# A change to a kernel

A Trainium2 kernel in raw Bass. Each change is traced through the code before it is run; then its result is given, and at the end why.

## The inputs

From the reference program:

~~~python
kernel_name = 'mk_perceiver_d2_seqx_r4_950e23'
~~~

The reference program's inputs, by name, type and shape:

~~~text
x: float32 [8, 64, 512]
ctx_512: float32 [8, 1601, 128]
L0_xattn_Wq: float32 [512, 512]
L0_xattn_Wkv_expand: float32 [1024, 128]
L0_xattn_Wout: float32 [512, 512]
L0_attn_w_qkv: float32 [512, 1536]
L0_attn_w_proj: float32 [512, 512]
L0_ffn_Wg: float32 [2, 512, 8]
L0_ffn_bg: float32 [2, 8]
L0_ffn_Wup: float32 [6, 512, 256]
L0_ffn_bup: float32 [6, 256]
L0_ffn_Wsw: float32 [6, 256, 256]
L0_ffn_bsw: float32 [6, 256]
L0_ffn_Wdn: float32 [6, 256, 512]
L0_ffn_bdn: float32 [6, 512]
L0_ffn_Wsu: float32 [512, 512]
L0_ffn_bsu: float32 [512]
L0_ffn_Wsa: float32 [256, 256]
L0_ffn_bsa: float32 [256]
L0_ffn_Wsd: float32 [512, 512]
L0_ffn_bsd: float32 [512]
L1_xattn_Wq: float32 [2048, 512]
L1_xattn_w_kc_q: float32 [16, 128, 384]
L1_xattn_w_kc_kv: float32 [16, 128, 128]
L1_xattn_W_qr: float32 [16, 384, 64]
L1_xattn_W_kr: float32 [16, 128, 64]
L1_xattn_Wo: float32 [512, 2048]
L1_attn_W_in: float32 [4384, 512]
L1_attn_conv_w: float32 [2304, 4]
L1_attn_conv_b: float32 [2304]
L1_attn_dt_bias: float32 [32]
L1_attn_A_log: float32 [32]
L1_attn_D_param: float32 [32]
L1_attn_norm_w: float32 [2048]
L1_attn_W_out: float32 [512, 2048]
L1_ffn_gate_w: float32 [512, 8]
L1_ffn_Wg: float32 [8, 512, 256]
L1_ffn_Wu: float32 [8, 512, 256]
L1_ffn_Wd: float32 [8, 256, 512]
L1_ffn_A: float32 [8, 512, 16]
L1_ffn_B: float32 [8, 16, 512]
~~~

## The kernel

This version passes the check below. Parts that the changes do not touch are left out, as marked.

~~~python
from contextlib import ExitStack
import numpy as np
import concourse.bass as bass
from concourse import mybir
F32 = mybir.dt.float32
F32R = mybir.dt.float32r
BF16 = mybir.dt.bfloat16
ALU = mybir.AluOpType
ACT = mybir.ActivationFunctionType
AX_X = mybir.AxisListType.X
P = 128
B, S, H = 8, 64, 512
T = B * S
FT = H // P
G = T // P
CTX, CD = 1601, 128
NH, HD = 16, 32
HPT = P // HD
# ... lines 19 to 23 left out
QT = XQ // P
KT = 13
LASTK = CTX - (KT - 1) * P
MH, MP, MN = 32, 64, 128
INNER = MH * MP
IT = INNER // P
CONV_K = 4
LORA = 16
MASKED = -1e30
CHUNK = 8 * P
# ... lines 34 to 40 stand in the diff
             ("D3", (P,), 1), ("D3", (5 * P, 5 * P), 7), ("D3", (5 * P, 4 * P), 1),
             ("E", (CHUNK,), 1), ("E", (CHUNK, CHUNK), IT // 2), ("E", (CHUNK, CHUNK), 4),
             ("F", (half,) + (CHUNK,) * 5 + (half,), 1), ("F", (CHUNK,) * 6, 3), ("F", (CHUNK,), 1)]
    return plan
def plan_starts():
    starts, n = {}, 0
    for stage, widths, reps in stream_plan():
        starts.setdefault(stage, n)
# ... lines 49 to 52 left out
    at, found = 0, {}
# ... lines 54 to 61 left out
SMALLS, SMALL_COLS = offsets([
# ... lines 63 to 65 left out
def shape_constants():
# ... lines 67 to 74 left out
    rope = np.zeros((P, P), np.float32)
# ... lines 76 to 81 left out
    def angles(n, dim):
        exponent = (np.arange(0, dim, 2, dtype=np.float32) / np.float32(dim)).astype(np.float64)
        inv = np.float32(1.0) / (10000.0 ** exponent).astype(np.float32)
# ... lines 85 to 91 left out
    tiles = lambda a: a.reshape(QT, P, S).transpose(1, 0, 2)
# ... lines 93 to 106 left out
def lay_out(i):
    def tile(w, k, m):
        return w[k * P:(k + 1) * P, m * P:(m + 1) * P]
    def rows(a):
        return np.concatenate([a, np.zeros((P - a.shape[0], a.shape[1]), a.dtype)]) if a.shape[0] < P else a
    chunks = []
    def chunk(*tiles):
        chunks.append(np.concatenate(tiles, axis=1))
    wq, wkv, wo = i["L0_xattn_Wq"].T, i["L0_xattn_Wkv_expand"].T, i["L0_xattn_Wout"].T
    chunk(*[tile(wkv, 0, FT + m) for m in range(FT)], *[tile(wkv, 0, m) for m in range(FT)])
    for f in range(FT):
        chunk(*[tile(wq, k, f) for k in range(FT)])
    def projection(w):
        for m in range(0, FT, 2):
# ... lines 121 to 131 stand in the diff
        for m in tiles:
            chunk(*[tile(w, k, o + m) for k in range(FT)])
    def sw_c(e):
        w = i["L0_ffn_Wsw"][e] if e < GATED else i["L0_ffn_Wsa"]
        chunk(*[tile(w, k, m) for m in range(2) for k in range(2)])
    def down_c(e):
        w = i["L0_ffn_Wdn"][e] if e < GATED else i["L0_ffn_Wsd"][(e - GATED) * FF:(e - GATED + 1) * FF]
        for m in range(0, FT, 2):
            chunk(*[tile(w, k, n) for n in (m, m + 1) for k in range(2)])
    for _ in range(2):
# ... lines 142 to 223 left out
    tiles = np.concatenate([ctx, np.zeros((B, KT * P - CTX, CD), np.float32)], axis=1)
# ... lines 225 to 230 left out
def perceiver_stack(nc, x_in, ctx_first, ctx_in, weights, small_in, constants_in, rope_k_in, x_out):
    starts = plan_starts()
    last_stage = LAST_STAGE
    with ExitStack() as held:
        def sb(name, shape, dt=F32, scope=None):
            return (scope or held).enter_context(nc.sbuf_tensor(name, shape, dt))
        def sem(name):
            return held.enter_context(nc.semaphore(name))
# ... lines 239 to 248 left out
        psum = held.enter_context(nc.psum_tensor("psum", [P, 8, 512], F32))
        def bank(k):
            return psum[:, k, :]
        def by_batch(ap):
            return ap.rearrange("p (b s) -> p b s", s=S)
        def by_parity(ap, odd):
            return ap.rearrange("p (g e s) -> p g e s", e=2, s=S)[:, :, odd, :]
        def over_batches(ap):
            return ap.unsqueeze(1).broadcast_to([P, B, S])
        def constant(name, rows=P):
            first, width = CONSTANTS[name]
            return const[0:rows, first:first + width]
        def small_at(name, rows=P):
# ... lines 262 to 264 left out
        xn = sb("xn", [P, 2, FT, T], F32R, ln_scope)
# ... lines 266 to 268 left out
        with ExitStack() as scope:
# ... lines 270 to 272 left out
            mask_b = sb("mask_b", [P, 4, S], BF16, scope)
            q_raw = sb("q_raw", [P, T], F32, scope)
# ... lines 275 to 287 stand in the diff
            gate_s = sb("gate_s", [P, 8, G, NE], F32, scope)
            pairs_s = sb("pairs_s", [P, 2, G, NE, NE], F32, scope)
# ... lines 290 to 354 left out
        chunk_split = sem("chunk_split")
        pool_started = sem("pool_started")
        chunk_used = sem("chunk_used")
# ... lines 358 to 362 left out
        stored = sem("stored")
        v_done, keys_done = sem("v_done"), sem("keys_done")
# ... lines 365 to 371 stand in the diff
        logits, logits_in = sem("logits"), sem("logits_in")
        gated, gate_exp = sem("gated"), sem("gate_exp")
# ... lines 374 to 382 left out
        mixed_out = sem("mixed_out")
        second_in, second_high, second_low = sem("second_in"), sem("second_high"), sem("second_low")
# ... lines 385 to 390 stand in the diff
        q_lat, q_lat_in = sem("q_lat"), sem("q_lat_in")
        tables_in, ctx_loaded = sem("tables_in"), sem("ctx_loaded")
# ... lines 393 to 426 left out
        def run_region(eng, region, step):
            _, n0, at0, widths, reps = region
# ... lines 429 to 458 left out
        def weight(slot, part, t, rows=P):
            return wpair[0:rows, slot, part, t * P:(t + 1) * P]
        @block.sync
        def _(sp):
# ... lines 463 to 471 left out
            for region in REGIONS:
                if region[1] == starts["D1"] + 2:
                    stage, n0, at0, widths, reps = region
# ... lines 475 to 487 left out
                if region[0] == "A":
                    _, n0, at0, widths, _ = region
# ... lines 490 to 506 left out
        def _(pool):
# ... lines 508 to 547 left out
            def decays_low(i):
# ... lines 549 to 552 left out
                for half in range(2):
                    pool.tensor_tensor(decay_in[:, i % 2, 1, 2 * half:2 * half + 2, :, :], upto,
                                       a_low[:, 2 * half:2 * half + 2, 4 * i:4 * i + 4].unsqueeze(3)
                                       .broadcast_to([P, 2, 4, S]), ALU.mult).then_inc(decay_low, 1)
# ... lines 557 to 566 left out
            for region in REGIONS:
# ... lines 568 to 571 left out
                if region[0] == "E" and region[1] == starts["E"] + 1:
                    _, n0, at0, widths, reps = region
# ... lines 574 to 589 left out
                _, n0, at0, widths, reps = region
# ... lines 591 to 603 left out
                with pool.Fori(1, B // 2) as i:
                    for j in range(2):
                        whole(context_steps(2 * i + j, j, True))
        CB, DB, EB, FB = starts["C"], starts["D1"], starts["E"], starts["F"]
        D3B = starts["D3"]
        BB = starts["B"]
        A_OUT, B_OUT, E_OUT = 1 + FT, BB + 2 + 2 * FT, EB + 1 + IT
        SPREAD_0 = (0, GATED, 2 * GATED)
        GATE_STEPS = (15, 15, 19)
# ... lines 613 to 619 stand in the diff
            base = CB + C_CHUNKS * p
            return base + (m if e == 0 else 3 + m if e == 1 else 5 + 2 * m if e == 2 else 5 * e - 4 + m)
# ... lines 622 to 626 left out
        def turned_batch(i, k, last):
            return 2 * i + 1 if k < 3 else 2 * i + 2 if k in (4, 5, 6) and not last else None
# ... lines 629 to 647 left out
        def _(pe):
            def product(out, w, act, start=False, stop=False):
                pe.matmul(out, w(0), act(0), start=start, stop=False)
                pe.matmul(out, w(0), act(1), start=False, stop=False)
                return pe.matmul(out, w(1), act(0), start=False, stop=stop)
            def tokens(pair, k):
                return lambda part: pair[:, part, k, :]
            def tile_of(slot, t):
                return lambda part: weight(slot, part, t)
            def chunk_ready(n):
                pe.wait_ge(chunk_split, n + 1)
# ... lines 659 to 667 left out
            def square_sums(k, half, pair):
                pe.wait_ge(ln_squared, 4 * k + 2 * half + pair + 1)
# ... lines 670 to 683 left out
            def normal_ready(k, half, f):
                pe.wait_ge(ln_low, 8 * k + 4 * half + f + 1)
            def half_tokens(half, f):
                return lambda part: xn[:, part, f, HALVES[half]]
            def normal_tiles(k, tiles):
                for half in range(2):
                    for f in range(FT):
                        normal_ready(k, half, f)
                        for out, weights_of, signal in tiles:
                            mm = product(out[:, HALVES[half]], weights_of(f), half_tokens(half, f),
                                         start=f == 0, stop=f == FT - 1)
                            if half and f == FT - 1:
                                mm.then_inc(signal, 1)
            def slot_tile(slot, first_tile):
                return lambda f: tile_of(slot, first_tile + f)
            def wide(slot, first_tile, act, out, kts=FT, close=True):
                for k in range(kts):
                    mm = product(out, tile_of(slot, first_tile + k), tokens(act, k),
                                 start=k == 0, stop=close and k == kts - 1)
                return mm
            def attention_scores(u, masked):
                pe.wait_ge(q_in, u + 1)
                if masked:
                    pe.wait_ge(setup, 6)
# ... lines 708 to 713 stand in the diff
                    pe.matmul(bank(3 + h)[:, 0:4 * S], ident_b[:, :], mask_b[:, :, :].rearrange("p c k -> p (c k)"),
                              start=True, stop=False)
                for c in range(4):
                    for half in range(2):
                        tokens_b = slice((4 * half + c) * S, (4 * half + c + 1) * S)
                        for h in range(HPT):
                            rows = slice(h * HD, (h + 1) * HD)
                            mm = pe.matmul(bank(3 + h)[half * S:(half + 1) * S, c * S:(c + 1) * S], q_t[rows, tokens_b],
                                           k_t[rows, u if masked else 0, tokens_b], start=not masked,
                                           stop=not masked or c == 3)
# ... lines 724 to 775 stand in the diff
                for g in range(G):
                    all_values(0, g, lambda part, k: first_pair[:, part, :], 1).then_inc(v_done, 1)
                for m in range(FT):
                    if m < 2:
                        pe.wait_ge(ln_log, m + 1)
                    product(bank(4 + m), tile_of(0, FT + m), lambda part: first_pair[:, part, :],
                            start=True, stop=True).then_inc(keys_done if m < FT - 1 else chunk_used, 1)
            def project(n, slot, k_bank):
                chunk_ready(n)
                return wide(slot, 0, xn, bank(k_bank)).then_inc(chunk_used, 1)
            layer_norm(0, 0, context_products)
            pe.wait_ge(v_in, 4)
            chunk_ready(1)
# ... lines 789 to 842 stand in the diff
                    mm = product(bank(4)[0:NE, :], gate_tile(p)(k), tokens(xn, k), start=k == 0, stop=k == FT - 1)
# ... lines 844 to 846 left out
            def turn_logits(p):
                pe.wait_ge(logits_in, p + 1)
                for g in range(G):
                    mm = pe.transpose(bank(4)[:, g * NE:(g + 1) * NE], logit_rows[:, g * P:(g + 1) * P],
                                      constant("ident", NE)[:, 0:NE])
# ... lines 852 to 861 left out
            def two_tiles(n, slot, act, first_bank, signal, kts=FT):
                chunk_ready(n)
                wide(slot, 0, act, bank(first_bank), kts).then_inc(signal, 1)
                wide(slot, kts, act, bank(first_bank + 1), kts).then_inc(chunk_used, 1)
# ... lines 866 to 958 left out
            if runs("D"):
# ... lines 960 to 1016 left out
                def turn_keys(b, part, k_bank):
                    if part == 0:
                        pe.wait_ge(kv_step, 3 * b + 3)
                    for k in range(*KEY_TILES[part]):
                        rows = P if k < KT - 1 else LASTK
# ... lines 1022 to 1037 left out
                def turn_exp(i, k, q, k_bank):
                    if q == 0:
                        pe.wait_ge(exp_done, 6 * (8 * i + k) + 9)
                    for t in range(2 * q, min(2 * q + 2, KT)):
                        rows = P if t < KT - 1 else LASTK
# ... lines 1043 to 1047 left out
                def add_values(i, k, q):
# ... lines 1049 to 1058 left out
                    for t in range(2 * q, min(2 * q + 2, KT)):
                        rows = P if t < KT - 1 else LASTK
# ... lines 1061 to 1137 left out
                def latent_head(h, j):
                    slot = (D3B + j) % 2
# ... lines 1140 to 1146 left out
            if runs("E"):
# ... lines 1148 to 1196 left out
                def mamba_outputs(i):
                    pe.wait_ge(mixed, 2 * i + 2)
                    pe.wait_ge(xdt_ready, 2 * i + 2)
                    for m in range(2):
                        for g in range(G):
                            for hh in range(2):
                                for half in range(2):
                                    rows = slice(half * S, (half + 1) * S)
# ... lines 1205 to 1247 left out
            if runs("F"):
# ... lines 1249 to 1256 left out
                wide(FB % 2, 0, xn, bank(2)).then_inc(second, 1)
                turn_logits(2)
                wide(FB % 2, FT, xn, bank(3)).then_inc(chunk_used, 1)
# ... lines 1260 to 1270 left out
                wide(FB % 2, 0, xn, bank(2)).then_inc(second, 1)
# ... lines 1272 to 1274 left out
                wide(FB % 2, FT, xn, bank(3)).then_inc(chunk_used, 1)
# ... lines 1276 to 1297 left out
        def _(act):
            def layer_norm(k):
                def squares(half, pair):
                    act.wait_ge(ln_centred, 4 * k + 2 * half + pair + 1)
                    act.activation(sq[:, 2 * pair:2 * pair + 2, HALVES[half]], xc[:, 2 * pair:2 * pair + 2, HALVES[half]],
                                   ACT.Square).then_inc(ln_squared, 1)
                def deviation(half):
# ... lines 1305 to 1309 left out
                    act.activation(rstd[:, cols], rstd[:, cols], ACT.Exp, scale=-0.5).then_inc(ln_rstd, 1)
                def high(half, f):
                    act.wait_ge(ln_normal, 8 * k + 4 * half + f + 1)
                    act.copy(xn[:, 0, f, HALVES[half]], xc[:, f, HALVES[half]]).then_inc(ln_high, 1)
# ... lines 1314 to 1320 left out
                for f in range(1, FT):
                    high(0, f)
# ... lines 1323 to 1380 stand in the diff
                    act.copy(wide_w[:, e, :], bank(banks[e])).then_inc(spread_in, 1)
            def logits_copy(p):
                act.wait_ge(logits, p + 1)
                act.copy(logit_rows, bank(4)[0:NE, :]).then_inc(logits_in, 1)
            def gate_exps(p):
                act.wait_ge(gate_step, GATE_0[p] + 3)
                act.activation(gate_s[:, 2, :, :], gate_s[:, 1, :, :], ACT.Exp).then_inc(gate_exp, 1)
# ... lines 1388 to 1402 left out
            def middle_high(p, e):
# ... lines 1404 to 1407 left out
                for m in range(2):
                    act.wait_ge(mid_step, 4 * expert + m + 3)
                    act.copy(mid_pairs[:, e % 2, 0, m, :], mid[:, m, :]).then_inc(mid_high, 1)
            if runs("C"):
                layer_norm(2)
                for p in range(2):
# ... lines 1414 to 1430 left out
                    for m in range(FT if p == 0 else 0):
                        act.wait_ge(second_in, m + 1)
                        act.copy(xn[:, 0, m, :], sq[:, m, :]).then_inc(second_high, 1)
            if runs("D"):
                layer_norm(3)
                def latent_queries_in(h):
                    act.wait_ge(q_lat, h + 1)
                    act.copy(big[:, :].rearrange("p (b c) -> p b c", b=B)[:, :, h * S:(h + 1) * S],
                             by_batch(bank(7))).then_inc(q_lat_in, 1)
                def states_high(h):
                    act.wait_ge(hk_done, h) if h else act.wait_ge(chunk_used, DB + 1)
                    act.copy(hk_pair[:, h % 2, 0, :], bank(6 if h == 1 else 0)).then_inc(hk_high, 1)
                def absorb_highs(h):
                    act.wait_ge(chunk_used, DB + 2 * h + 2)
                    act.copy(absorb_pair[:, h % 2, 0, :], bank(7)[:, 0:QT * P]).then_inc(absorb_high, 1)
# ... lines 1446 to 1450 left out
                for h in range(XH):
                    for k in range(QT):
# ... lines 1453 to 1455 left out
                        act.copy(turned_pair[:, h % 2, 0, k, :], bank(1 + k)).then_inc(rope_high, 1)
# ... lines 1457 to 1482 left out
                def exp_t_in(i, k, q, k_bank):
                    act.wait_ge(exp_t, 7 * (8 * i + k) + q + 1)
                    rows, width = (P, 512) if q < 6 else (LASTK, 256)
                    act.copy(expo_t[0:rows, q % 4, 0, 0:width], bank(k_bank)[0:rows, 0:width]
                             ).then_inc(exp_t_high, 1)
                def units(i, last):
                    for k in range(8):
# ... lines 1490 to 1493 left out
                        def turned_in(count):
                            for _ in range(count):
                                kind, q, k_bank, _ = next(groups)
# ... lines 1497 to 1560 left out
            if runs("E"):
# ... lines 1562 to 1565 left out
                def conv_inputs(v, first, second, tile):
                    for m in range(2):
# ... lines 1568 to 1574 left out
                        act.activation(conv_acc[:, m, :], bank(m), ACT.Identity, bias=conv_b[:, tile + m:tile + m + 1],
                                       scale=conv_w[:, w:w + 1]).then_inc(conv_last, 1)
# ... lines 1577 to 1609 left out
                def gated_high(c):
# ... lines 1611 to 1614 left out
                    for kk in range(2):
# ... lines 1616 to 1618 left out
                        act.activation(gated_pair[:, 2 * (c % 2) + kk, 0, :], gated, ACT.Copy,
                                       scale=small_at("norm_w")[:, tile:tile + 1]).then_inc(gh_high, 1)
# ... lines 1621 to 1626 left out
                act.activation(rstd[:, :], bank(6), ACT.Ln, bias=eps[:, 0:1], scale=H / INNER).then_inc(norm_log, 1)
                act.wait_ge(norm_log, 1)
                act.activation(rstd[:, :], rstd[:, :], ACT.Exp, scale=-0.5).then_inc(norm_inv, 1)
            if runs("F"):
# ... lines 1631 to 1633 left out
                act.copy(lora_h[:, :], bank(7)).then_inc(lora_in, 1)
# ... lines 1635 to 1648 left out
        def _(dve):
            def low(out, value, high):
                return dve.tensor_tensor(out, value, high.bitcast(F32), ALU.subtract)
            def layer_norm(k, meanwhile=None):
# ... lines 1653 to 1657 left out
                def normalise(half):
                    cols = HALVES[half]
                    dve.wait_ge(ln_rstd, 2 * k + half + 1)
                    for f in range(FT + 1):
                        if f < FT:
                            dve.tensor_tensor(xc[:, f, cols], xc[:, f, cols], rstd[:, cols], ALU.mult).then_inc(ln_normal, 1)
                        if f:
                            dve.wait_ge(ln_high, 8 * k + 4 * half + f)
                            low(xn[:, 1, f - 1, cols], xc[:, f - 1, cols], xn[:, 0, f - 1, cols]).then_inc(ln_low, 1)
# ... lines 1667 to 1671 left out
                normalise(0)
# ... lines 1673 to 1686 stand in the diff
                dve.tensor_copy(first_pair[:, 0, :], first_raw[:, :]).then_inc(setup, 1)
                dve.wait_ge(setup, 3)
                low(first_pair[:, 1, :], first_raw[:, :], first_pair[:, 0, :]).then_inc(setup, 1)
                dve.wait_ge(smalls_in, 32)
                dve.tensor_copy(ident_b[:, :], constant("ident")).then_inc(setup, 1)
                dve.tensor_copy(mask_b[:, :, :], constant("causal").unsqueeze(1).broadcast_to([P, 4, S])).then_inc(setup, 1)
                for n, name in enumerate(("c_gate", "f_gate")):
                    w = small_at(name).rearrange("p (n k e) -> p n k e", k=FT, e=NE)
                    high, rest = (gate_w[:, part, 2 * n:2 * n + (2, 1)[n], :, :] for part in range(2))
# ... lines 1696 to 1716 stand in the diff
                                for pair in range(2)]
                for pair in range(2):
                    dve.tensor_reduce(neg_max[:, 2 * pair:2 * pair + 2, :], score_blocks[pair], AX_X, ALU.max,
                                      negate=True).then_inc(maxed, 1)
                for pair in range(2):
                    heads = slice(2 * pair, 2 * pair + 2)
                    dve.wait_ge(maxed, 2 * u + pair + 1)
# ... lines 1724 to 1774 stand in the diff
                    ins.then_inc(gate_step, 1)
                    self.at += 1
                    dve.wait_ge(gate_step, self.at)
            step = Steps()
            def bcast(ap):
                return ap.broadcast_to([P, G, NE])
            def take_top(values, count, weights_in):
                theirs = values.unsqueeze(2).broadcast_to([P, G, NE, NE])
# ... lines 1783 to 1800 left out
            def gate_c(p):
                first_b, _ = SMALLS["c_gate_bias"]
# ... lines 1803 to 1833 left out
            def hidden_low(p, e):
                expert = NE * p + e
                for m in range(2):
                    dve.wait_ge(hid_high, 2 * expert + m + 1)
                    low(hid_pair[:, 1, m, :], hid[:, e % 2, m, :], hid_pair[:, 0, m, :]).then_inc(hid_low, 1)
            def products_c(p, e):
# ... lines 1840 to 1842 left out
                for m in range(2):
                    dve.wait_ge(silu_done, 2 * expert + m + 1)
                    dve.tensor_tensor(mid[:, m, :], act_o[:, m, :], hid[:, e % 2, m, :], ALU.mult).then_inc(mid_step, 1)
# ... lines 1846 to 2091 left out
                dve.tensor_copy(after_r[:, :], constant("after"))
# ... lines 2093 to 2245 left out
~~~

## The check

Each version is built for the chip and then run in the instruction-level simulator with its race detector on. The run must end, and the outputs must be finite and agree with the reference within bounds. A version can fail by a data race, a semaphore race, a deadlock, NaN or inf, wrong values, a read of memory that it has not written, or a refusal by the build. The simulator fills memory that was never written with NaN and refuses most reads of bytes that still belong to an earlier tile.

## Change 1, to the kernel above

~~~diff
--- before.py
+++ after.py
@@ -34,7 +34,7 @@
 def stream_plan():
     half = CHUNK // 2
     plan = [("A", (CHUNK,) + (half,) * FT + (CHUNK, CHUNK), 1),
-            ("B", (CHUNK, CHUNK), 1), ("B", (half, half), FT), ("B", (CHUNK, CHUNK), 1)]
+            ("B", (half, half, CHUNK, CHUNK), 1), ("B", (half, half), FT - 1), ("B", (CHUNK, CHUNK), 1)]
     for _ in range(2):
         plan += [("C", (half,) * 10, NE // 2)]
     plan += [("D1", (half, CHUNK), 1), ("D1", (6 * P, CHUNK), XH - 2), ("D1", (6 * P, half, 6 * P), 1),
@@ -121,11 +121,12 @@
             chunk(*[tile(w, k, n) for n in (m, m + 1) for k in range(FT)])
     projection(wo)
     w = i["L0_attn_w_qkv"]
-    for k in range(0, FT, 2):
-        chunk(*[tile(w, n, 2 * FT + m) for n in (k, k + 1) for m in range(FT)])
     for f in range(FT):
         for o in (0, FT):
             chunk(*[tile(w, k, o + f) for k in range(FT)])
+        if f == 0:
+            for k in range(0, FT, 2):
+                chunk(*[tile(w, n, 2 * FT + m) for n in (k, k + 1) for m in range(FT)])
     projection(i["L0_attn_w_proj"])
     def up_c(e, tiles=(0, 1)):
         w, o = (i["L0_ffn_Wup"][e], 0) if e < GATED else (i["L0_ffn_Wsu"], 2 * (e - GATED))
@@ -275,13 +276,13 @@
             k_raw = sb("k_raw", [P, T], F32, scope)
             q_t = sb("q_t", [P, T], F32, scope)
             k_t = sb("k_t", [P, FT, T], F32, scope)
-            turned = sb("turned", [P, 2, T], F32, scope)
+            ones = sb("ones", [P, HD], F32, scope)
+            inv = sb("inv", [P, 2, T // 2], F32, scope)
+            heads_f = sb("heads_f", [P, T], F32, scope)
             v_tok = sb("v_tok", [P, G, H], F32, scope)
             prob = sb("prob", [P, 2, HPT, 4, S], F32, scope)
             prob_t = sb("prob_t", [P, HPT, 2, P], F32, scope)
             neg_max = sb("neg_max", [P, HPT, 4], F32, scope)
-            row_sum = sb("row_sum", [P, HPT, 4], F32, scope)
-            row_inv = sb("row_inv", [P, HPT, 4], F32, scope)
             heads_out = sb("heads_out", [P, 2, FT, T], F32R, scope)
         with ExitStack() as scope:
             wide_w = sb("wide_w", [P, NE, T], F32, scope)
@@ -365,7 +366,6 @@
         q_in, k_in, v_in = sem("q_in"), sem("k_in"), sem("v_in")
         qk_turned, rope_steps = sem("qk_turned"), sem("rope_steps")
         scores, maxed, shifted, expd = sem("scores"), sem("maxed"), sem("shifted"), sem("expd")
-        row_summed, row_inverted, normal = sem("row_summed"), sem("row_inverted"), sem("normal")
         prob_turned, prob_in = sem("prob_turned"), sem("prob_in")
         attended, heads_high, heads_low = sem("attended"), sem("heads_high"), sem("heads_low")
         out_done = sem("out_done")
@@ -385,6 +385,7 @@
         x_kept = sem("x_kept")
         hk_done, hk_high, hk_low = sem("hk_done"), sem("hk_high"), sem("hk_low")
         absorb_high, absorb_low = sem("absorb_high"), sem("absorb_low")
+        heads_summed, inv_log, inverse, heads_scaled = sem("heads_summed"), sem("inv_log"), sem("inverse"), sem("heads_scaled")
         q_big, q_turned = sem("q_big"), sem("q_turned")
         q_by_cos, q_by_sin, q_rotated = sem("q_by_cos"), sem("q_by_sin"), sem("q_rotated")
         rope_high, rope_low = sem("rope_high"), sem("rope_low")
@@ -613,7 +614,10 @@
         GATE_0 = (0, 15, 30)
         C_SPREAD_BANKS = (5, 6, 4, 7, 5, 6)
         F_SPREAD_BANKS = (6, 7, 5, 6, 7, 5, 6, 7)
-        LN_BANKS = ((6, 4, 5),) + ((6, 7, 3),) * 2 + ((0, 1, 2),) * 3
+        LN_BANKS = ((6, 4, 5), (1, 2, 7), (6, 7, 2)) + ((0, 1, 2),) * 3
+        A_OUT_BANKS, B_OUT_BANKS = (3, 4, 5, 6), (0, 1, 3, 5)
+        def attention_banks(u):
+            return ((1, 2), (1, 2), (7, 0)) if u < FT else ((3, 5), (4, 6), (7, 2))
         ROW_CHUNKS = ((0, 400), (400, 400), (800, 400), (1200, 401))
         C_CHUNKS = 5 * NE
         def up_chunk(p, e, m):
@@ -708,6 +712,8 @@
                     pe.wait_ge(k_in, FT)
                 else:
                     pe.wait_ge(rope_steps, 6 * (u - FT) + 6)
+                    if u > FT:
+                        pe.wait_ge(inv_log, u)
                 if u:
                     pe.wait_ge(shifted, 2 * u)
                 for h in range(HPT if masked else 0):
@@ -724,52 +730,58 @@
                 mm.then_inc(scores, 1)
             def attention_turns(u):
                 for pair in range(2):
-                    pe.wait_ge(normal, 2 * u + pair + 1)
+                    pe.wait_ge(expd, 2 * u + pair + 1)
                     if pair == 0 and u:
-                        pe.wait_ge(heads_low, 2 * u)
+                        pe.wait_ge(inv_log, u)
                     for n in range(4):
                         h, j = 2 * pair + n // 2, n % 2
-                        mm = pe.transpose(bank(1 + pair)[:, n * P:(n + 1) * P],
+                        mm = pe.transpose(bank(attention_banks(u)[0][pair])[:, n * P:(n + 1) * P],
                                           prob[:, u % 2, h, 2 * j:2 * j + 2, :].rearrange("p c k -> p (c k)"),
                                           constant("ident"))
                     mm.then_inc(prob_turned, 1)
-            def attention_values(u, odd_bank):
+            def attention_values(u):
+                _, sum_banks, value_banks = attention_banks(u)
                 pe.wait_ge(prob_in, 2 * u + 2)
+                for odd in range(2):
+                    rows = slice(odd * S, (odd + 1) * S)
+                    for h in range(HPT):
+                        mm = pe.matmul(bank(sum_banks[odd])[h * HD:(h + 1) * HD, 0:2 * P], ones[rows, :],
+                                       prob_t[rows, h, :, :].rearrange("p j q -> p (j q)"), start=True, stop=True)
+                mm.then_inc(heads_summed, 1)
                 if u:
-                    pe.wait_ge(heads_low, 2 * u)
-                if odd_bank == 1:
-                    pe.wait_ge(k_in, u + 1 if u == 2 * FT - 1 else u + 3 if u < 2 * FT - 2 else 2 * FT)
-                elif u < FT - 2:
+                    pe.wait_ge(heads_scaled, 2 * u)
+                if u < FT - 2:
                     pe.wait_ge(q_in, u + 3)
                 for g in range(G):
                     for h in range(HPT):
                         for odd in range(2):
                             rows = slice(odd * S, (odd + 1) * S)
                             at = (2 * g + odd) * S
-                            mm = pe.matmul(bank(odd_bank if odd else 7)[h * HD:(h + 1) * HD, at:at + S],
+                            mm = pe.matmul(bank(value_banks[odd])[h * HD:(h + 1) * HD, at:at + S],
                                            v_tok[rows, g, (u % FT) * P + h * HD:(u % FT) * P + (h + 1) * HD],
                                            prob_t[rows, h, g % 2, (g // 2) * S:(g // 2 + 1) * S],
                                            start=True, stop=True)
                 mm.then_inc(attended, 1)
-            def all_values(slot, g, act, kts, first_k=0, last=True):
+            def all_values(slot, g, act, kts, first_k=0, last=True, first_bank=0):
                 for k in range(kts):
-                    mm = product(bank(g), lambda part, k=k: act(part, first_k + k)[:, g * P:(g + 1) * P],
+                    mm = product(bank(first_bank + g), lambda part, k=k: act(part, first_k + k)[:, g * P:(g + 1) * P],
                                  lambda part, k=k: wpair[:, slot, part, H * k:H * (k + 1)],
                                  start=first_k + k == 0, stop=last and k == kts - 1)
                 return mm
-            def out_projection(n0, tiles, norm):
+            def out_products(n0, banks, units, tiles, heads):
+                for k in heads:
+                    pe.wait_ge(heads_low, 2 * (units - FT + k + 1))
+                    for m in tiles:
+                        product(bank(banks[m]), tile_of((n0 + m // 2) % 2, FT * (m % 2) + k), tokens(heads_out, k),
+                                start=k == 0)
+            def last_out_products(n0, banks, units, norm):
                 for m in range(FT):
                     if m == FT - 1:
                         means(norm, (0, 1))
-                    c, at = divmod(m, 2)
-                    if at == 0:
-                        chunk_ready(n0 + c)
-                    for k in range(FT):
-                        if m == 0:
-                            pe.wait_ge(heads_low, 2 * (tiles - FT + k + 1))
-                        mm = product(bank(2 + m), tile_of((n0 + c) % 2, FT * at + k), tokens(heads_out, k),
-                                     start=k == 0, stop=k == FT - 1)
-                    mm.then_inc(chunk_used if at else out_done, 1)
+                    if m == 0:
+                        pe.wait_ge(heads_low, 2 * units)
+                    product(bank(banks[m]), tile_of((n0 + m // 2) % 2, FT * (m % 2) + FT - 1), tokens(heads_out, FT - 1),
+                            stop=True).then_inc(chunk_used if m % 2 else out_done, 1)
             def context_products():
                 pe.wait_ge(setup, 4)
                 chunk_ready(0)
@@ -789,54 +801,56 @@
             normal_tiles(0, [(bank(0), slot_tile(1, 0), chunk_used)])
             attention_scores(0, True)
             project(2, 0, 0)
-            for u in range(FT):
-                if u < FT - 1:
-                    attention_scores(u + 1, True)
+            for u in range(FT - 1):
+                attention_scores(u + 1, True)
                 attention_turns(u)
                 if u < FT - 2:
                     project(u + 3, (u + 1) % 2, 0)
-                attention_values(u, 0)
-            out_projection(A_OUT, FT, 1)
+                attention_values(u)
+            chunk_ready(A_OUT)
+            chunk_ready(A_OUT + 1)
+            pe.wait_ge(shifted, 2 * FT)
+            out_products(A_OUT, A_OUT_BANKS, FT, range(FT), (0,))
+            attention_turns(FT - 1)
+            out_products(A_OUT, A_OUT_BANKS, FT, range(FT), (1,))
+            attention_values(FT - 1)
+            out_products(A_OUT, A_OUT_BANKS, FT, range(FT), (2,))
+            last_out_products(A_OUT, A_OUT_BANKS, FT, 1)
             if runs("B"):
                 layer_norm(1, 2)
                 slot = BB % 2
-                for half in range(2):
-                    for c in range(2):
-                        chunk_ready(BB + c)
-                        normal_ready(1, half, 2 * c + 1)
-                        for g in (2 * half, 2 * half + 1):
-                            mm = all_values((BB + c) % 2, g, lambda part, k: xn[:, part, k, :], 2, 2 * c, c == 1)
-                            if c == 1 and g < G - 1:
-                                mm.then_inc(v_done, 1)
-                        if half:
-                            mm.then_inc(chunk_used, 1)
-                def queries_and_keys(f):
-                    for side in range(2):
-                        if f == 0:
-                            pe.wait_ge(v_in, G + side + 1)
-                        if side and f >= 2:
-                            pe.wait_ge(prob_in, 2 * (FT + f - 2) + 2)
-                        project(BB + 2 + 2 * f + side, (slot, 1 - slot)[side], side)
-                    if f == 0:
-                        pe.wait_ge(v_in, G + 3)
-                    for side, (raw, arrived) in enumerate(((q_raw, q_in), (k_raw, k_in))):
-                        pe.wait_ge(arrived, FT + f + 1)
-                        if side:
-                            pe.wait_ge(q_in, FT + f + 1)
-                        pe.matmul(bank((2, 0)[side]), constant("rope"), raw[:, :], start=True, stop=True
-                                  ).then_inc(qk_turned, 1)
-                queries_and_keys(0)
+                chunk_ready(BB + 1)
+                normal_tiles(1, [(bank(0), slot_tile(slot, 0), chunk_used), (bank(1), slot_tile(1 - slot, 0), chunk_used)])
+                def rope_products(f):
+                    for side, raw in enumerate((q_raw, k_raw)):
+                        pe.wait_ge(rope_steps, 6 * f + 2 * side + 2)
+                        pe.matmul(bank(side), constant("rope"), raw[:, :], start=True, stop=True).then_inc(qk_turned, 1)
+                for c in range(2):
+                    chunk_ready(BB + 2 + c)
+                    if c:
+                        rope_products(0)
+                    for g in range(G):
+                        mm = all_values((BB + c) % 2, g, lambda part, k: xn[:, part, k, :], 2, 2 * c, c == 1, 3)
+                        if c == 1 and g < G - 1:
+                            mm.then_inc(v_done, 1)
+                    mm.then_inc(chunk_used, 1)
                 pe.wait_ge(v_in, 2 * G)
                 attention_scores(FT, False)
-                queries_and_keys(1)
-                for f in range(FT):
-                    if f < FT - 1:
-                        attention_scores(FT + f + 1, False)
+                for f in range(FT - 1):
+                    for side in range(2):
+                        project(BB + 4 + 2 * f + side, (slot, 1 - slot)[side], side)
                     attention_turns(FT + f)
-                    if f < FT - 2:
-                        queries_and_keys(f + 2)
-                    attention_values(FT + f, 1)
-                out_projection(B_OUT, 2 * FT, 2)
+                    rope_products(f + 1)
+                    attention_values(FT + f)
+                    attention_scores(FT + f + 1, False)
+                chunk_ready(B_OUT)
+                out_products(B_OUT, B_OUT_BANKS, 2 * FT, (0, 1), (0, 1))
+                attention_turns(2 * FT - 1)
+                out_products(B_OUT, B_OUT_BANKS, 2 * FT, (0, 1), (2,))
+                attention_values(2 * FT - 1)
+                chunk_ready(B_OUT + 1)
+                out_products(B_OUT, B_OUT_BANKS, 2 * FT, (2, 3), (0, 1, 2))
+                last_out_products(B_OUT, B_OUT_BANKS, 2 * FT, 2)
             def gate_products(p):
                 pe.wait_ge(setup, 10)
                 for k in range(FT):
@@ -1323,58 +1337,60 @@
                 deviation(1)
                 for f in range(FT):
                     high(1, f)
-            def queries_in(u, n, rope):
+            def queries_in(u, n):
                 act.wait_ge(chunk_used, n + 1)
-                act.mul((q_raw if rope else q_t)[:, :], bank(0), HD ** -0.5).then_inc(q_in, 1)
-                if rope:
-                    act.wait_ge(chunk_used, n + 2)
-                    act.copy(k_raw[:, :], bank(1)).then_inc(k_in, 1)
+                act.mul(q_t[:, :], bank(0), HD ** -0.5).then_inc(q_in, 1)
             def values_in(stage):
                 for g in range(G):
-                    act.wait_ge(v_done, G * stage + g + 1) if stage == 0 or g < G - 1 else act.wait_ge(chunk_used, BB + 2)
-                    act.copy(v_tok[:, g, :], bank(g)).then_inc(v_in, 1)
+                    act.wait_ge(v_done, G * stage + g + 1) if stage == 0 or g < G - 1 else act.wait_ge(chunk_used, BB + 4)
+                    act.copy(v_tok[:, g, :], bank(3 * stage + g)).then_inc(v_in, 1)
             def attention_exps(u):
                 for pair in range(2):
                     heads = prob[:, u % 2, 2 * pair:2 * pair + 2, :, :].rearrange("p h c k -> p (h c k)")
                     act.wait_ge(shifted, 2 * u + pair + 1)
-                    act.activation(heads, heads, ACT.Exp).then_inc(expd, 1)
+                    act.activation(heads, heads, ACT.Exp, scale=1.0 if u < FT else HD ** -0.5).then_inc(expd, 1)
             def attention_turned_in(u):
                 for pair in range(2):
                     act.wait_ge(prob_turned, 2 * u + pair + 1)
-                    act.copy(prob_t[:, 2 * pair:2 * pair + 2, :, :].rearrange("p h j q -> p (h j q)"), bank(1 + pair)
-                             ).then_inc(prob_in, 1)
-            def attention_out(u, odd_bank):
-                act.wait_ge(attended, u + 1)
-                for odd, k_bank in enumerate((7, odd_bank)):
-                    act.copy(by_parity(heads_out[:, 0, u % FT, :], odd), by_parity(bank(k_bank), odd)
+                    act.copy(prob_t[:, 2 * pair:2 * pair + 2, :, :].rearrange("p h j q -> p (h j q)"),
+                             bank(attention_banks(u)[0][pair])).then_inc(prob_in, 1)
+            def attention_inverse(u):
+                even, odd = attention_banks(u)[1]
+                act.wait_ge(heads_summed, u + 1)
+                if u:
+                    act.wait_ge(heads_scaled, 2 * u)
+                act.activation(inv[:, :, :], psum[:, even:odd + 1:odd - even, 0:2 * P], ACT.Ln).then_inc(inv_log, 1)
+                act.wait_ge(inv_log, u + 1)
+                act.activation(inv[:, :, :], inv[:, :, :], ACT.Exp, scale=-1.0).then_inc(inverse, 1)
+            def attention_out(u):
+                for odd in range(2):
+                    act.wait_ge(heads_scaled, 2 * u + odd + 1)
+                    act.copy(by_parity(heads_out[:, 0, u % FT, :], odd), by_parity(heads_f[:, :], odd)
                              ).then_inc(heads_high, 1)
             act.wait_ge(setup, 2)
             layer_norm(0)
             values_in(0)
-            queries_in(0, 1, False)
-            queries_in(1, 2, False)
+            queries_in(0, 1)
+            queries_in(1, 2)
             attention_exps(0)
             for u in range(FT):
                 attention_turned_in(u)
                 if u < FT - 1:
                     attention_exps(u + 1)
                 if u < FT - 2:
-                    queries_in(u + 2, u + 3, False)
-                attention_out(u, 0)
+                    queries_in(u + 2, u + 3)
+                attention_inverse(u)
+                attention_out(u)
             if runs("B"):
                 layer_norm(1)
                 values_in(1)
-                for f in range(2):
-                    queries_in(FT + f, BB + 2 + 2 * f, True)
-                    if f == 0:
-                        attention_exps(FT)
+                attention_exps(FT)
                 for f in range(FT):
                     attention_turned_in(FT + f)
+                    attention_inverse(FT + f)
+                    attention_out(FT + f)
                     if f < FT - 1:
                         attention_exps(FT + f + 1)
-                    if f < FT - 2:
-                        queries_in(FT + f + 2, BB + 6 + 2 * f, True)
-                    attention_out(FT + f, 1)
             def spread_copies(p, experts, banks):
                 for e in experts:
                     act.wait_ge(spread, SPREAD_0[p] + e + 1)
@@ -1673,14 +1689,15 @@
                 normalise(1)
             def add_tile(m, k):
                 dve.tensor_tensor(x[:, m, :], x[:, m, :], bank(k), ALU.add).then_inc(x_ready, 1)
-            def add_projection(stage, n0):
+            def add_projection(stage, n0, banks):
                 for c in range(2):
                     dve.wait_ge(out_done, 2 * stage + c + 1)
-                    add_tile(2 * c, 2 * c + 2)
+                    add_tile(2 * c, banks[2 * c])
                     dve.wait_ge(chunk_used, n0 + c + 1)
-                    add_tile(2 * c + 1, 2 * c + 3)
+                    add_tile(2 * c + 1, banks[2 * c + 1])
             dve.memset(zero_b[:, :], 0.0).then_inc(setup, 1)
             dve.memset(eps[:, :], 1e-5).then_inc(setup, 1)
+            dve.memset(ones[:, :], 1.0)
             dve.memset(mean_w[:, :], 1.0 / H).then_inc(mean_set, 1)
             def first_inputs():
                 dve.wait_ge(inputs_in, 16)
@@ -1696,21 +1713,18 @@
                     dve.tensor_copy(high, w).then_inc(setup, 1)
                     dve.wait_ge(setup, 7 + 2 * n)
                     low(rest, w, high).then_inc(setup, 1)
-            def rope(u):
-                at = 6 * (u - FT)
-                sides = ((q_raw, q_in, q_t[:, :], 2), (k_raw, k_in, k_t[:, 0, :], 0))
-                for raw, arrived, out, _ in sides:
-                    dve.wait_ge(arrived, u + 1)
-                    if u > FT:
-                        dve.wait_ge(scores, u)
-                    dve.tensor_tensor(by_batch(out), by_batch(raw[:, :]), over_batches(constant("cos_b")),
-                                      ALU.mult).then_inc(rope_steps, 1)
-                for side, (_, _, out, k_bank) in enumerate(sides):
-                    dve.wait_ge(qk_turned, 2 * (u - FT) + side + 1)
-                    dve.tensor_tensor(by_batch(turned[:, side, :]), by_batch(bank(k_bank)),
-                                      over_batches(constant("sin_b")), ALU.mult).then_inc(rope_steps, 1)
-                    dve.wait_ge(rope_steps, at + 2 * side + 3)
-                    dve.tensor_tensor(out, out, turned[:, side, :], ALU.add).then_inc(rope_steps, 1)
+            def rope_parts(f):
+                for side, (out, raw) in enumerate(((q_t[:, :], q_raw), (k_t[:, 0, :], k_raw))):
+                    dve.wait_ge(chunk_used, BB + (4 + 2 * (f - 1) if f else 0) + side + 1)
+                    if f:
+                        dve.wait_ge(scores, FT + f)
+                    for to, table in ((out, "cos_b"), (raw[:, :], "sin_b")):
+                        dve.tensor_tensor(by_batch(to), by_batch(bank(side)), over_batches(constant(table)),
+                                          ALU.mult).then_inc(rope_steps, 1)
+            def rope_sums(f):
+                for side, out in enumerate((q_t[:, :], k_t[:, 0, :])):
+                    dve.wait_ge(qk_turned, 2 * f + side + 1)
+                    dve.tensor_tensor(out, out, bank(side), ALU.add).then_inc(rope_steps, 1)
             def attention_shifts(u):
                 dve.wait_ge(scores, u + 1)
                 score_blocks = [psum[:, 3 + 2 * pair:5 + 2 * pair, 0:4 * S].rearrange("p h (c k) -> p h c k", k=S)
@@ -1724,51 +1738,44 @@
                     dve.tensor_tensor(prob[:, u % 2, heads, :, :], score_blocks[pair],
                                       neg_max[:, heads, :].unsqueeze(3).broadcast_to([P, 2, 4, S]), ALU.add
                                       ).then_inc(shifted, 1)
-            def attention_normal(u):
-                for pair in range(2):
-                    heads = slice(2 * pair, 2 * pair + 2)
-                    dve.wait_ge(expd, 2 * u + pair + 1)
-                    dve.tensor_reduce(row_sum[:, heads, :], prob[:, u % 2, heads, :, :], AX_X, ALU.add
-                                      ).then_inc(row_summed, 1)
-                dve.wait_ge(row_summed, 2 * u + 2)
-                dve.reciprocal(row_inv[:, :, :], row_sum[:, :, :]).then_inc(row_inverted, 1)
-                dve.wait_ge(row_inverted, u + 1)
-                for pair in range(2):
-                    heads = slice(2 * pair, 2 * pair + 2)
-                    dve.tensor_tensor(prob[:, u % 2, heads, :, :], prob[:, u % 2, heads, :, :],
-                                      row_inv[:, heads, :].unsqueeze(3).broadcast_to([P, 2, 4, S]), ALU.mult
-                                      ).then_inc(normal, 1)
-            def attention_out(u, odd_bank):
-                for odd, k_bank in enumerate((7, odd_bank)):
+            def attention_scaled(u):
+                dve.wait_ge(inverse, u + 1)
+                dve.wait_ge(attended, u + 1)
+                for odd, k_bank in enumerate(attention_banks(u)[2]):
+                    in_order = lambda ap: by_parity(ap, odd).rearrange("p (q j) s -> p q j s", j=2)
+                    dve.tensor_tensor(in_order(heads_f[:, :]), in_order(bank(k_bank)),
+                                      inv[:, odd, :].rearrange("p (j q s) -> p q j s", j=2, s=S), ALU.mult
+                                      ).then_inc(heads_scaled, 1)
+            def attention_out(u):
+                for odd in range(2):
                     dve.wait_ge(heads_high, 2 * u + odd + 1)
-                    low(by_parity(heads_out[:, 1, u % FT, :], odd), by_parity(bank(k_bank), odd),
+                    low(by_parity(heads_out[:, 1, u % FT, :], odd), by_parity(heads_f[:, :], odd),
                         by_parity(heads_out[:, 0, u % FT, :], odd)).then_inc(heads_low, 1)
             layer_norm(0, first_inputs)
             for m in range(FT):
                 dve.wait_ge(keys_done, m + 1) if m < FT - 1 else dve.wait_ge(chunk_used, 1)
                 dve.tensor_copy(k_t[:, m, :], bank(4 + m)).then_inc(k_in, 1)
             attention_shifts(0)
-            attention_normal(0)
             for u in range(FT):
                 if u < FT - 1:
                     attention_shifts(u + 1)
-                    attention_normal(u + 1)
-                attention_out(u, 0)
-            add_projection(0, A_OUT)
+                attention_scaled(u)
+                attention_out(u)
+            add_projection(0, A_OUT, A_OUT_BANKS)
             if runs("B"):
                 layer_norm(1)
-                rope(FT)
+                rope_parts(0)
+                rope_sums(0)
                 attention_shifts(FT)
-                attention_normal(FT)
-                rope(FT + 1)
                 for f in range(FT):
                     if f < FT - 1:
+                        rope_parts(f + 1)
+                        rope_sums(f + 1)
+                    attention_scaled(FT + f)
+                    if f < FT - 1:
                         attention_shifts(FT + f + 1)
-                        attention_normal(FT + f + 1)
-                    if f < FT - 2:
-                        rope(FT + f + 2)
-                    attention_out(FT + f, 1)
-                add_projection(1, B_OUT)
+                    attention_out(FT + f)
+                add_projection(1, B_OUT, B_OUT_BANKS)
             class Steps:
                 at = 0
                 def __call__(self, ins):
~~~

### Trace

1. Hunks in order.
- `stream_plan`: B becomes q0, k0 (half), two v chunks (CHUNK), three (half, half) pairs, then two out chunks.
- `lay_out`: the v chunks move behind f=0's q and k.
- SBUF: `turned`, `row_sum`, `row_inv` go; `ones`, `inv`, `heads_f` come.
- Semaphores: `row_summed`, `row_inverted`, `normal` go; `heads_summed`, `inv_log`, `inverse`, `heads_scaled` come.
- Banks: new `LN_BANKS`, `A_OUT_BANKS`, `B_OUT_BANKS`, `attention_banks`.
- PE: scores add an `inv_log` wait; turns wait on `expd` and `inv_log`; values add ones-matmuls; the out projection is split; the A and B loops are reordered.
- ACT: B loses `queries_in`; Exp gets a scale; Ln/Exp inverse added.
- DVE: `ones` memset, rope recast, softmax normalisation replaced by `attention_scaled`.

2. Plan and layout. Old B had 2+8+2 = 12 chunks, new B has 4+6+2 = 12. Stage A has 1+4+2 = 7, so BB = 7 and `B_OUT = BB + 2 + 2 * FT` = 17 = BB+10. The layout gives q0, k0, v, v, then q1, k1 and so on, four tiles per half chunk. `slot = BB % 2` = 1; chunk 7 uses slot 1, chunk 8 slot 0, the v chunks (BB+c)%2. Consistent.

3. Space. Removed: 4096 + 64 + 64 = 4224 bytes per partition. Added: 128 + 2048 + 2048 = 4224. The net change is zero.

4. Softmax arithmetic. After the transpose, `prob_t[odd*64+k, h, j, half*64+q]` holds batch 4·half+2j+odd, so g = 2·half+j, as `g % 2` and `g // 2` read it. The ones-matmul leaves the sum at column (j, half, q) of `sum_banks[odd]`. `attention_scaled` views `inv` as `p (j q s) -> p q j s` and the values as g = (q j), so columns agree. Each parity uses another row tile and another bank; nothing here orders the two parities, and by the Trainium skill's PSUM page different row tiles cannot access the same PSUM bank at the same time. Ln over `psum[:, 1:3:1, 0:256]` or `psum[:, 4:7:2, 0:256]` gives two blocks of 256, the shape of `inv`. The largest shifted score is 0, so each sum is at least 1. The B scale moved from q to Exp and is positive, so the maximum still serves.

5. Rope. R(raw·sin) equals (R·raw)·sin only if paired rows share sin. The tables are in left-out lines, so this stays undecided. The counts hold: four increments from `rope_parts` and two from `rope_sums`; PE waits 6f+2 and 6f+4, and scores wait 6f+6.

6. Does PE overwrite a value bank in stage A? `attention_banks(u)` gives value banks (7, 0) for u < 4, and `project(u + 3, (u + 1) % 2, 0)` also writes bank 0.
- u=0: `attention_scores(1)`, `attention_turns(0)`, `project(3, 1, 0)`, then `attention_values(0)`, which waits `q_in` 3 (ACT has read the projection) and writes banks 7 and 0. `attended` becomes 1.
- DVE: `attention_shifts(1)`, then `attention_scaled(0)`, whose odd trip reads bank 0 and brings `heads_scaled` to 2.
- u=1 on PE: `attention_scores(2)` waits `q_in` 3 and `shifted` 4; `attention_turns(1)` waits `expd` 3, `inv_log` 1, `expd` 4; then `project(4, 0, 0)` writes bank 0.

7. Does any of those waits imply `heads_scaled` ≥ 2?
- `shifted` 4 comes from `attention_shifts(1)`, ahead of `attention_scaled(0)` on DVE.
- `expd` 3 and 4 come from ACT's `attention_exps(1)`, which needs only `shifted` 3 and 4.
- `q_in` 3 comes from `queries_in(2, 3)`, ahead of ACT's `attention_inverse(0)`.
- `inv_log` 1 is the Ln of unit 0, which needs only `heads_summed` 1, an increment PE makes before the value matmuls even finish.
- `project` waits only `chunk_ready(4)`, a weight-split count. The split code is left out, but the printed waiters on `heads_scaled` are ACT's inverse and out and PE's `attention_values` for u ≥ 1, which follows this `project`.

The old turns waited `heads_low` 2u, which covered DVE's reads of both value banks. The replacement covers only the sum banks. So PE's write of bank 0 is unordered with DVE's read of it. This is a data race in stage A.

8. How close are they in time? `attention_scores(2)` and eight transposes stand between, so the read may well finish first. That is timing, not a wait; it does not order the accesses. A detector that works by ordering reports it either way; one that works by actual overlap might not.

9. Other banks. In B, the projections use banks 0 and 1 and the values 7 and 2, so the collision does not recur there. B turns into banks 3 and 5 follow `expd`, hence `shifted`. Sums into 4 and 6 follow both `expd` counts; the next scores wait `inv_log`. `out_products` in A waits `shifted` 8 before banks 3 to 6. `last_out_products` waits all `heads_low`, which frees 0, 1, 2, 7 in A and 4, 6, 7, 2 in B for the norm. Stage C's use of bank 2 beside `LN_BANKS[2]` is in left-out lines.

10. `ones` is written without an increment; is it ordered with PE? The next DVE instruction increments `mean_set`, and PE's first ones-matmul follows `prob_in` 2, which descends from much later DVE increments. ScalarE and VectorE queues are strict FIFO by the Trainium skill's PSUM page, so a later DVE completion follows the memset. Closed.

11. B's first scores. `attention_scores` still opens with `pe.wait_ge(q_in, u + 1)`, outside the `masked` branch and untouched. The printed increments of `q_in` are in `queries_in`, now called for u = 0, 1 and u+2 = 2, 3: four in all. `attention_scores(FT, False)` has u = 4 and waits for 5. The old B called `queries_in` four more times; those calls are gone. PE therefore stops there; `rope_parts(1)` on DVE waits for `scores` 5, and ACT's `attention_exps(4)` waits for `shifted` 9. This is a hang whenever stage B runs.

12. Weighing. Two faults stand: the unordered bank 0 write at u=1 of stage A, and the unreachable `q_in` 5 at the start of stage B's scores. The hang is certain once execution gets there. The race has no ordering wait on any schedule, and its accesses run well before stage B. A detector checking accesses as the run proceeds should stop at bank 0; if it misses the pair because the read ended earlier, the deadlock follows. The forecast is a failure, most likely the data race first, with deadlock close behind.

Verdict before the run: it fails with a data race (chance of passing: 2 in 100).

### Result

The version failed with a data race.

~~~text
PsumBankConflict: PSUM bank conflict (core 0): PE WRITE(psum) and the earlier DVE READ(psum) both use PSUM bank 0, partitions 0-31, and nothing orders them: the earlier instruction is DVE instruction #46 and engine PE is only synchronized with DVE instructions through #44.
Prior Instruction I-11292 : DVE TensorTensor out=[dt.float32@heads_f_set+64:[[512, 128], [128, 4], [1, 64]]] in=[dt.float32@psum_set+64:[[4096, 128], [128, 4], [1, 64]], dt.float32@inv_set+256:[[512, 128], [64, 2], [128, 2], [1, 64]]] op=AluOpType.mult  update:S[heads_scaled]++1
Current Instruction I-2075 :  PE Matmult wait:S[chunk_split]>=5 out=[dt.float32@psum_set:[[4096, 128], [1, 512]]] in=[dt.float32r@xn_set:[[4096, 128], [1, 512]], dt.float32r@wpair_set:[[4096, 128], [1, 128]]] start_tensor_calc=True stop_tensor_calc=False tile_size=(128, 128) tile_position=(0, 0) 
~~~

## Trying a fix

Steps 6 and 7 found the reported pair: PE's `project(4, 0, 0)`, waiting `chunk_split` 5, against DVE #46, the odd read of bank 0 in `attention_scaled(0)`, with PE synchronized only through #44. It must wait for `heads_scaled` 2. Step 11's unreachable `q_in` 5 needs its wait restricted to masked units.

~~~diff
--- before.py
+++ after.py
@@ -707,6 +707,6 @@
                 return mm
             def attention_scores(u, masked):
-                pe.wait_ge(q_in, u + 1)
                 if masked:
+                    pe.wait_ge(q_in, u + 1)
                     pe.wait_ge(setup, 6)
                     pe.wait_ge(k_in, FT)
@@ -806,4 +806,6 @@
                 attention_turns(u)
                 if u < FT - 2:
+                    if u:
+                        pe.wait_ge(heads_scaled, 2 * u)
                     project(u + 3, (u + 1) % 2, 0)
                 attention_values(u)
~~~

At u=1 the wait for `heads_scaled` 2 follows both DVE value reads of unit 0. They need only `attended` 1, `inverse` 1 and `scores` 2: `attended` and `scores` come from earlier PE work, and `inverse` from ACT behind `heads_summed` 1, so no cycle appears. Unmasked scores keep `rope_steps`, which covers writes of `q_t` and `k_t`. Nothing is allocated. The remaining risks are the rope tables and the new layer-norm banks beside left-out stage C lines, so a pass is likely but not certain. Chance of passing: 77 in 100.

The patched version failed with a data race.

~~~text
RaceCondition: Single-core race (core 0)
WRITE(heads_f) without proper synchronization with prior op READ(heads_f) which is DVE instruction #63, but this WRITE is only synchronized with DVE instructions through #62.
Prior Instruction I-11321 : DVE TensorTensor wait:S[heads_high]>=5 out=[dt.float32r@heads_out_set+3072:[[4096, 128], [128, 4], [1, 64]]] in=[dt.float32@heads_f_set:[[512, 128], [128, 4], [1, 64]], dt.float32@heads_out_set+1024:[[4096, 128], [128, 4], [1, 64]]] op=AluOpType.subtract  update:S[heads_low]++1
Current Instruction I-11326 : DVE TensorTensor wait:S[attended]>=4 out=[dt.float32@heads_f_set:[[512, 128], [128, 4], [1, 64]]] in=[dt.float32@psum_set+3584:[[4096, 128], [128, 4], [1, 64]], dt.float32@inv_set:[[512, 128], [64, 2], [128, 2], [1, 64]]] op=AluOpType.mult  update:S[heads_scaled]++1
~~~

### A second try, on top of the first

The bank 0 race of the first try is gone, and another one that it hid now shows. DVE #63, in `attention_out(u)`, waits `heads_high` 5, so it is the even subtraction of u=2 and reads `heads_f`. The current write waits `attended` 4: it is the even product of `attention_scaled(3)`, overwriting `heads_f` while DVE is synchronized only through #62. At earlier units `attention_shifts(u + 1)` stands between and its `maxed` waits cover those reads; the last unit has no shifts. The change's single `heads_f` sets this off. A repair that keeps the one buffer must order each subtraction of the previous unit before the product that overwrites its part of `heads_f`. Waiting `heads_low` 2u inside `attention_scaled` supplies that in both stages, keeping the one buffer.

~~~diff
--- before.py
+++ after.py
@@ -1742,4 +1742,6 @@
                                       ).then_inc(shifted, 1)
             def attention_scaled(u):
+                if u:
+                    dve.wait_ge(heads_low, 2 * u)
                 dve.wait_ge(inverse, u + 1)
                 dve.wait_ge(attended, u + 1)
~~~

Each earlier unit increments `heads_low` twice on DVE, before `attention_scaled(u)` in program order, so 2u is always reached and no cycle arises. It covers the reads at units 3 and 7. In stage B, `neg_max`, `q_t` and `k_t` are reused behind `scores`, and `inv` behind `heads_scaled`. Stage B has not yet been reached by a run, so its rope tables, the removed `q_in` wait and the left-out uses of bank 2 remain the risks. Chance of passing: 77 in 100.

The patched version passed the check.

The pass confirms that the three hunks together satisfy the check, also in stage B (two add a wait, and the `q_in` hunk takes one away from the unmasked scores); no run tested the `q_in` hunk alone, and the patched version was not run on a chip. The patch cures the faults. It gives up starting the products before both earlier subtractions complete. "`attention_shifts(u + 1)` stands between" holds in stage A only: in stage B `rope_parts` and `rope_sums` stand there, with their `qk_turned` waits.

## Why change 1 failed

The rule comes from the first message: the accesses of two engines to the same partitions of one PSUM bank need waits that order them. The old kernel had the same project on bank 0, protected by `pe.wait_ge(heads_low, 2 * u)` in `attention_turns`. The second rule comes from the second message: for the race detector, DVE's program order alone does not order its write after its own earlier read of the same bytes; a wait that reaches that read, or an explicit drain between the two, has to. The old kernel had no `heads_f`.

The Trainium skill's PSUM page says that a TensorE write and a VectorE read of one bank and quadrant at once raise `PSUM_COLLISION` and that the reader mostly gets wrong data, so on a chip the result could be wrong whenever the two overlap (not run).

The trace in hindsight. The forecast was right. Step 7 decided it. Step 11 names the wrong place for DVE: `attention_shifts(FT)` stands before `rope_parts(1)` and already waits for `scores` 5, so DVE would stop there. The first message settles step 8: the checker goes by ordering ("nothing orders them"). Step 11's second fault is real in the code, but no run reached it; in the patched version the wait stands under `if masked:`. No step looked at the reuse of `heads_f` on DVE, the fault that the second run showed. Steps 5, 7 and 9 touched left-out lines (rope tables, the weight split, stage C). The patched version's pass settles the first and last for the simulator. Step 10 drew completion order from a FIFO queue; the pass settles that only in the simulator.

To carry over. When a change replaces a late wait such as `heads_low` with an earlier one such as `inv_log`, list every PSUM bank whose readers the old wait covered and find, for each next PE write to that bank, a wait that still reaches the last reader. Do the same for each new buffer that is reused, such as `heads_f`, even when one engine both reads and rewrites it, and check the last trip of the loop by itself.
